# A change to a kernel

A Trainium2 kernel in raw Bass. Each change is traced through the code before it is run; then its result is given, and at the end why.

## The inputs

From the reference program:

~~~python
kernel_name = 'mk_perceiver_d2_seqx_r4_fcc7f2'
~~~

The reference program's inputs, by name, type and shape:

~~~text
x: float32 [32, 64, 256]
ctx_1024: float32 [32, 256, 256]
itok_BxS_0_511: int32 [32, 64]
fside_SxS2_0: float32 [64, 256]
L0_xattn_w_kv_comp: float32 [256, 64]
L0_xattn_w_q_down: float32 [256, 96]
L0_xattn_w_q_up: float32 [96, 1024]
L0_xattn_w_q_rope: float32 [96, 1024]
L0_xattn_w_k_up: float32 [64, 1024]
L0_xattn_w_k_rope: float32 [64, 64]
L0_xattn_w_v_up: float32 [64, 1024]
L0_xattn_w_out: float32 [1024, 256]
L0_attn_W_in: float32 [1024, 256]
L0_attn_conv_w: float32 [512, 4]
L0_attn_conv_b: float32 [512]
L0_attn_W_x: float32 [96, 512]
L0_attn_W_dt: float32 [512, 64]
L0_attn_b_dt: float32 [512]
L0_attn_A_log: float32 [512, 16]
L0_attn_Dp: float32 [512]
L0_attn_W_out: float32 [256, 512]
L0_ffn_gate_w: float32 [64, 256]
L0_ffn_gate_b: float32 [64]
L0_ffn_w1: float32 [64, 176, 256]
L0_ffn_w2: float32 [64, 256, 176]
L0_ffn_w3: float32 [64, 176, 256]
L0_ffn_ws1: float32 [352, 256]
L0_ffn_ws2: float32 [256, 352]
L0_ffn_ws3: float32 [352, 256]
L1_xattn_Wq: float32 [16, 256, 16]
L1_xattn_bq: float32 [16, 16]
L1_xattn_Wk: float32 [16, 256, 16]
L1_xattn_bk: float32 [16, 16]
L1_xattn_Wv: float32 [16, 256, 16]
L1_xattn_bv: float32 [16, 16]
L1_xattn_Wo: float32 [256, 256]
L1_xattn_bo: float32 [256]
L1_attn_Wq: float32 [256, 256]
L1_attn_Wk: float32 [256, 256]
L1_attn_Wv: float32 [256, 256]
L1_attn_Wo: float32 [256, 256]
L1_ffn_w_router: float32 [256, 64]
L1_ffn_b_router: float32 [64]
L1_ffn_we_gate: float32 [64, 256, 128]
L1_ffn_we_up: float32 [64, 256, 128]
L1_ffn_we_down: float32 [64, 128, 256]
L1_ffn_ws_gate: float32 [256, 128]
L1_ffn_ws_up: float32 [256, 128]
L1_ffn_ws_down: float32 [128, 256]
~~~

## The kernel

This version passes the check below. Parts that the changes do not touch are left out, as marked.

~~~python
from contextlib import ExitStack
import numpy as np
import concourse.bass as bass
from concourse import mybir
F32 = mybir.dt.float32
I32 = mybir.dt.int32
U32 = mybir.dt.uint32
BF16 = mybir.dt.bfloat16
F16 = mybir.dt.float16
ALU = mybir.AluOpType
ACT = mybir.ActivationFunctionType
AX_X = mybir.AxisListType.X
P = 128
B, S, D = 32, 64, 256
SK = 256
T = B * S
NT = T // P
KD = D // P
H = 16
# ... lines 20 to 28 left out
E = 64
CAP0, K0, I0, SI0 = 128, 6, 176, 352
K1, F1, NGR, TOPG, RSCALE = 8, 128, 8, 4, 2.5
# ... lines 32 to 34 left out
NB1 = T * K1 // P + E
NSUM = 3
# ... lines 37 to 40 left out
    def sb(self, name, shape, dt=F32):
        return self.ctx.enter_context(self.nc.sbuf_tensor(f"{self.name}_{name}", shape, dt))
# ... lines 43 to 48 left out
def bc(ap, shape):
    return ap.broadcast_to(shape)
# ... lines 51 to 57 left out
        self.bias = st.sb("lnbias", [P, NT])
# ... lines 59 to 108 left out
def in_steps(eng, parts, n, R, order=None):
    lag = len(parts) - 1
    assert n > lag // R
    def step(p, j, begun=lag + 1, over=0):
        for i in order or range(lag + 1):
            a = j + lag - i
            if parts[i] and over <= i < begun:
                parts[i](p + a // R, a % R)
    for j in range(-lag, 0):
        step(0, j, begun=lag + j + 1)
    rounds = n - 1 - (lag - 1) // R if lag else n
    with eng.Fori(0, rounds) as p:
        for j in range(R):
            step(p, j)
    for b in range(R * rounds, R * n):
        step(b // R, b % R, over=lag + b - R * n + 1)
def stage_mla(nc, e, d):
    st = Stage(nc, "a")
    sb, ps, sem = st.sb, st.ps, st.sem
    X, ident = e["X"], e["ident"]
    table = d["key_table"]
# ... lines 130 to 134 left out
    with st.ctx:
# ... lines 136 to 145 left out
        rows = sb("rows", [P, 2, NT])
# ... lines 147 to 158 left out
        xs = sb("xs", [P, 2, D])
# ... lines 160 to 171 left out
        clear = sb("clear", [P, (T + P) * D // (P * NCL)])
# ... lines 173 to 188 left out
        NXL = 4
        ctx_v = d["ctxT"].rearrange("(g b) p k n -> g p b k n", b=2)
        tab_v = table[0:KROWS, :].rearrange("(g j p) c -> g p j c", p=P, j=4)
        with nc.Block() as block:
# ... lines 193 to 236 left out
            def _(a):
# ... lines 238 to 245 left out
                for n in range(NXL):
                    lo, hi = n * NT // NXL, (n + 1) * NT // NXL
# ... lines 248 to 273 left out
            def _(v):
# ... lines 275 to 302 left out
                LAG = 3
# ... lines 304 to 327 left out
        with nc.Block() as block:
# ... lines 329 to 335 left out
            def _(g):
                def gathers(t):
# ... lines 338 to 340 left out
                    for j in range(LOOK):
                        g.indirect_dma_start(out=kg[:, t % KR, j, :], out_offset=None, in_=table[:, :],
                                             in_offset=bass.IndirectOffsetOnAxis(ap=idxt[:, t, j:j + 1], axis=0)
# ... lines 344 to 370 left out
            def _(pe):
                def wo_part(r):
                    if r:
                        pe.wait_ge(sem("wo_copied"), r)
                    for i in range(4):
                        h = 4 * r + i
                        lo = D * (i // 2)
# ... lines 378 to 381 left out
                    pe.wait_ge(sem("xs"), t + 1)
# ... lines 383 to 440 left out
            def _(a):
# ... lines 442 to 447 left out
                    a.activation(xs[:, t % 2, :], X[:, t, :], ACT.Identity, bias=ln.bias[:, t:t + 1], scale=ln.rstd[:, t:t + 1]).then_inc(sem("xs"), 1)
                def rows(t):
# ... lines 450 to 498 left out
            def _(v):
# ... lines 500 to 509 left out
                def sums(t, b):
# ... lines 511 to 513 left out
                    lo = 1 if b else 2
# ... lines 515 to 562 left out
def stage_mamba(nc, e, d):
    st = Stage(nc, "b")
    sb, ps, sem = st.sb, st.ps, st.sem
# ... lines 566 to 571 left out
    with st.ctx:
# ... lines 573 to 580 left out
        xs = sb("xs", [P, 2, D])
# ... lines 582 to 603 left out
        rows = d["bc_rows"]
# ... lines 605 to 634 left out
        with nc.Block() as block:
# ... lines 636 to 654 left out
                        pe.wait_ge(sem("xs"), 4 * g + 2 * r + 2)
# ... lines 656 to 712 left out
                            mm.then_inc(sem("last"), 1)
# ... lines 714 to 724 left out
            def _(a):
# ... lines 726 to 734 left out
                                     ).then_inc(sem("xs"), 1)
# ... lines 736 to 812 left out
                def decay(g, i):
# ... lines 814 to 821 left out
                    for j in range(CQ):
                        n = CQ * nq + j
                        ins = a.activation(dA[:, u % DB, j, :].rearrange("p (b l) -> p b l", b=NB)[:, :, 1:S], dv, ACT.Exp,
                                           scale=A[:, c, n:n + 1])
# ... lines 826 to 844 left out
            def _(q):
# ... lines 846 to 871 left out
                def gated(k):
                    g, c = k // NCH, k % NCH
                    q.wait_ge(sem("y_out"), k + 1)
                    q.wait_ge(sem("gate"), g + 1)
                    q.tensor_tensor(yz[:, c, :], yz[:, c, :], z[:, c, :], ALU.mult).then_inc(sem("yz"), 1)
# ... lines 877 to 886 left out
            def _(v):
# ... lines 888 to 929 left out
                def gated(k):
                    g, c = k // NCH, k % NCH
                    v.wait_ge(sem("h_free"), NQ * (k + 1))
                    v.wait_ge(sem("gate"), g + 1)
                    if g and c == 0:
                        reader_takes(v, "O", g - 1, 3)
                    v.tensor_tensor(yz[:, c, :], z[:, c, :], psy[:, k % 2, :], ALU.mult).then_inc(sem("yz"), 1)
# ... lines 937 to 948 left out
                    v.wait_ge(sem("last"), t // 2 + 1)
# ... lines 950 to 953 left out
def stage_moe(nc, e, d, layer, cross=None):
    st = Stage(nc, f"m{layer}")
    sb, ps, sem = st.sb, st.ps, st.sem
    X, ident = e["X"], e["ident"]
    capped = layer == 0
    K = K0 if capped else K1
    NB_ = E if capped else NB1
    NHB = 2 if capped else 1
    CW = [P, P, HB0 + I0B] if capped else [F1, F1]
# ... lines 963 to 966 left out
    totals = [d[f"y{layer}{n}"] for n in range(NSUM)] if capped else None
    y = None if capped else d["y1"]
    R, XR = 16 if capped else 8, 4
    UNITS = NSB * NG
    FIRST, SECOND = (2, 7) if capped else (2, 4)
# ... lines 972 to 978 stand in the diff
        w2all = None if capped else sb("w2all", [P, E, D])
        w13 = sb("w13", [P, R, KD, sum(CW)]) if capped else None
        w2 = sb("w2", [P, R, NHB, D]) if capped else None
        if not capped:
            oh, sc = sb("oh", [P, NT, K, E], BF16), sb("sc", [P, NT, E])
        x = Stage(nc, f"m{layer}x")
        xs = x.sem
        r = Stage(nc, f"m{layer}r")
        rs = r.sem
        def expert_weights(sp, b, j):
            sp.dma_start(w13[:, j].rearrange("p k i -> p (k i)"), d[f"m{layer}_w13"][bass.ds(b, 1)].rearrange("o p n -> (o p) n")).then_inc(xs("w", j), 16)
            if capped:
                sp.dma_start(w2[:, j, 0, :], d[f"m{layer}_w2"][bass.ds(b, 1), 0:P].rearrange("o p d -> (o p) d")).then_inc(xs("w", j), 16)
                sp.dma_start(w2[HB0:HB0 + I0B, j, 1, :], d[f"m{layer}_w2"][bass.ds(b, 1), P:I0].rearrange("o p d -> (o p) d")).then_inc(xs("w", j), 16)
# ... lines 993 to 1010 left out
        with r.ctx:
            gw, gb = r.sb("gw", [P, KD, E]), r.sb("gb", [P, E])
            iota, ltri, ones = r.sb("iota", [P, E]), r.sb("ltri", [P, P]), r.sb("ones", [P, P])
            iotab = r.sb("iotab", [P, 2])
            line, lineh = r.sb("line", [P, NB1]), r.sb("lineh", [P, NB1], F16)
            tokid = r.sb("tokid", [P, NT], I32)
            tokf = r.sb("tokf", [P, NT])
            nodest, notoken = r.sb("nodest", [P, 1]), r.sb("notoken", [P, 1])
# ... lines 1019 to 1025 stand in the diff
            def room(name, *shape):
                return cross.view(*shape) if capped else r.sb(name, [P, *shape])
            if capped:
                oh, sc = r.sb("oh", [P, NT, K, E], BF16), room("sc", NT, E)
            slotf = r.sb("slotf", [P, NT, K])
            sel = room("sel", NT, E)
            ex = room("ex", NT, E)
            row = r.sb("row", [P, 4, NT])
            top, topi, topf = r.sb("top", [P, NT, 8]), r.sb("topi", [P, NT, 8], U32), r.sb("topf", [P, NT, 8])
            pr = room("pr", HN, K, E)
# ... lines 1036 to 1044 left out
            place = room("place", 2, NT, K)
            slotv = r.sb("slotv", [P, 2, NB_])
            HQ = 16
            atp = r.sb("atp", [P, HQ, P], F16)
            atb = r.sb("atb", [P, HQ, NA], F16)
# ... lines 1050 to 1053 left out
            table = psc[:, 0:8, :].rearrange("p t e -> p (t e)")[:, 0:NA]
# ... lines 1055 to 1058 left out
                return [psT[n][:, :] for n in range(2)]
            def by_scalar(n):
                return n % 3 != 2 if capped else n % 3 == 2
            def act_count(n):
# ... lines 1063 to 1069 stand in the diff
                def _(sp):
                    for dst, src in LOADS:
                        sp.dma_start(dst, src).then_inc(rs("weights"), 16)
# ... lines 1073 to 1082 left out
                    if capped:
                        sp.wait_ge(rs("scores"), 2)
                        sp.dma_start(xn[:, D:D + E].rearrange("(t p) e -> p t e", p=P), sc[:, :, :]).then_inc(rs("scores_stored"), 16)
# ... lines 1086 to 1092 left out
                def _(pe):
# ... lines 1094 to 1121 left out
                    for n in range(2):
                        for k in range(K):
                            pe.wait_ge(rs("oh"), K * n + k + 1)
# ... lines 1125 to 1135 left out
                    for n in range(NT * K):
                        pe.wait_ge(rs("at", n % HQ), n // HQ + 1)
                        if by_scalar(n):
                            pe.wait_ge(rs("at_act"), act_count(n) + 1)
                        pe.matmul(table, atp[:, n % HQ, :], atb[:, n % HQ, :], start=(n == 0), stop=(n == NT * K - 1)
                                  ).then_inc(rs("at_used"), 1)
                def exps(a, n):
                    q = slice(HN * n, HN * n + HN)
                    if capped:
                        a.wait_ge(rs("shifted"), n + 1)
                        a.activation(ex[:, q, :], sc[:, q, :], ACT.Exp).then_inc(rs("exp"), 1)
                    else:
                        a.wait_ge(rs("logits"), HN * n + HN)
                        a.activation(ex[:, q, :], psc[:, q, :], ACT.Exp, scale=-1.0).then_inc(rs("exp"), 1)
                @block.scalar
                def _(a):
# ... lines 1152 to 1160 left out
                    for n in range(NT * K):
# ... lines 1162 to 1164 left out
                        if n >= HQ:
                            a.wait_ge(rs("at_used"), n - HQ + 1)
                        if capped:
                            if t % HN == 0:
                                a.wait_ge(rs("oh"), K * (t // HN) + k + 1)
                            a.activation(atb[:, n % HQ, :], oh[:, t, k, :], ACT.Copy, scale=tokf[:, t:t + 1]).then_inc(rs("at_act"), 1)
                        else:
                            m = act_count(n)
                            a.wait_ge(rs("far"), 1)
                            if m >= 2:
# ... lines 1175 to 1181 stand in the diff
                    def step(ins):
                        n_step[0] += 1
                        ins.then_inc(rs("chain"), 1)
                        v.wait_ge(rs("chain"), n_step[0])
# ... lines 1186 to 1190 left out
                    def chosen(n):
                        q, tiles = slice(HN * n, HN * n + HN), range(HN * n, HN * n + HN)
                        NE, NQ = [P, HN, E], [P, HN, NGR]
                        if capped:
                            v.wait_ge(rs("logits"), HN * n + HN)
                            step(v.tensor_reduce(row[:, 0, q], psc[:, q, :], AX_X, ALU.max))
                            v.tensor_tensor(sc[:, q, :], psc[:, q, :], bc(row[:, 0, q, None], NE), ALU.subtract).then_inc(rs("shifted"), 1)
# ... lines 1198 to 1200 left out
                            v.tensor_tensor(sc[:, q, :], ex[:, q, :], bc(row[:, 2, q, None], NE), ALU.mult).then_inc(rs("scores"), 1)
# ... lines 1202 to 1234 left out
                        for k in range(K):
                            v.tensor_tensor(oh[:, q, k, :], bc(iota[:, None, :], NE), bc(topf[:, q, k:k + 1], NE), ALU.is_equal).then_inc(rs("oh"), 1)
                    ln.vector_stats(v)
                    for t in range(XR):
                        normed(t)
                    v.wait_ge(rs("weights"), W_ALL)
# ... lines 1241 to 1251 stand in the diff
                    chosen(1)
                    NE = [P, NT, E]
                    step(v.memset(before[:, 0, :], 0.0))
# ... lines 1255 to 1259 left out
                    if not capped:
# ... lines 1261 to 1271 left out
                        v.tensor_scalar(ebc[:, :], ebc[:, :], float(E - 1), None, ALU.min).then_inc(rs("ebc"), 1)
                    shared_gated(v, FIRST, gate_up(FIRST)[1])
                    for n in range(2):
                        q = slice(HN * n, HN * n + HN)
                        for k in range(K):
                            ins = v.tensor_tensor(pr[:, :, k, :], oh[:, q, k, :], sel[:, q, :], ALU.mult)
                        step(ins)
                        step(v.tensor_reduce(slotf[:, q, :], pr[:, :, :, :], AX_X, ALU.add))
                        for m in range(FIRST + 1 + 2 * n, min(FIRST + 3 + 2 * n, SECOND)):
                            shared_gated(v, m, gate_up(m)[1])
# ... lines 1282 to 1288 stand in the diff
                        v.wait_ge(rs("block"), 1)
                        step(v.tensor_copy(place[:, :, :, :], sloti[:, :, :, :]))
                        v.tensor_scalar(far[:, :, :], place[:, 1, :, :], -1.0, None, ALU.mult).then_inc(rs("far"), 1)
                    for t in range(NT):
                        for k in range(K):
# ... lines 1294 to 1305 stand in the diff
                        step(v.tensor_copy(ebrow[:, :], psT[0][0:1, 0:NB_]))
                    v.wait_ge(rs("at_used"), NT * K)
# ... lines 1308 to 1315 stand in the diff
            xb = x.sb("xb", [P, R, D + E if capped else D])
            xe = x.sb("xe", [P, 2, KD, P])
            sg, hT = x.sb("sg", [P, 2, NHB, P]), x.sb("hT", [P, 2, NHB, P])
            yb = cross.area[:, 0:R * D].rearrange("p (j d) -> p j d", j=R) if capped else x.sb("yb", [P, R, D])
# ... lines 1320 to 1324 left out
            if capped:
                cross.for_queries(x)
                cross.bias = sg[0:1, 0].rearrange("p a n -> p (a n)")
                ln2 = RowStats(x, e)
                xs2 = sgs[:, :, :].rearrange("p a (b d) -> p (a b) d", d=D)
# ... lines 1330 to 1343 stand in the diff
                return (R // 2) * p + j // 2
            with nc.Block() as block:
                @block.sync
                def _(sp):
                    def weights(p, j):
                        b = R * p + j
# ... lines 1350 to 1358 stand in the diff
                    with sp.Fori(0, NR - 1) as p:
# ... lines 1360 to 1369 stand in the diff
                            if g >= RB:
                                sp.wait_ge(xs("summed"), NSUM * (g - RB + 1))
                            for s in range(NSUM):
                                if g == 0:
                                    n = (NB_ - NSUM + s) % NSUM
                                    sp.wait_ge(xs("y_added", n), 16 * len(range(n, NB_, NSUM)))
# ... lines 1376 to 1383 stand in the diff
                def _(g):
                    def rows(b):
                        j, n = b % R, b // R
                        if n:
                            g.wait_ge(xs("yb", b % 2), (b - R) // 2 + 1)
                            if capped:
                                g.wait_ge(xs("y_added", (b - R) % NSUM), 16 * ((b - R) // NSUM + 1))
                        g.indirect_dma_start(out=xb[:, j, :], out_offset=None, in_=xn,
                                             in_offset=bass.IndirectOffsetOnAxis(ap=tok[:, b:b + 1], axis=0)).then_inc(xs("xb", j), 16)
# ... lines 1393 to 1418 stand in the diff
                        u = j % 2
                        pe.wait_ge(xs("xb", j), 16 * (p + 1))
                        pe.wait_ge(xs("xe", u), used(p, j))
# ... lines 1422 to 1424 left out
                    def hidden(p, j):
                        u = j % 2
                        pe.wait_ge(xs("w", j), (48 if capped else 16) * (p + 1))
                        pe.wait_ge(xs("xe", u), used(p, j) + 1)
                        pe.wait_ge(xs("hT", u), used(p, j))
                        for n in range(len(CW)):
                            lo = sum(CW[:n])
# ... lines 1432 to 1435 left out
                    def output(p, j):
                        u = j % 2
                        pe.wait_ge(xs("hT", u), used(p, j) + 1)
                        pe.wait_ge(xs("yb", u), used(p, j))
# ... lines 1440 to 1451 left out
                    def shared_output(t):
# ... lines 1453 to 1455 left out
                        else:
                            pe.wait_ge(xs("xe" if t < 2 else "yb", t % 2), NB_ // 2)
# ... lines 1458 to 1467 left out
                    def bias_row():
# ... lines 1469 to 1472 left out
                        mm.then_inc(cs("bias"), 1)
                        pe.wait_ge(cs("bias_out"), 1)
                        pe.matmul(pbb, cross.one[:, :], cross.bias, start=True, stop=True).then_inc(cs("bias_rows"), 1)
# ... lines 1476 to 1499 left out
                def _(a):
                    def rows(p, j):
                        u = j % 2
                        a.wait_ge(xs("turned", u), used(p, j) + 1)
                        a.wait_ge(xs("h_done", u), used(p, j))
                        a.activation(xe[:, u].rearrange("p k n -> p (k n)"), psx[u][:, 0:D], ACT.Copy).then_inc(xs("xe", u), 1)
                    def gate(p, j):
                        u = j % 2
                        a.wait_ge(xs("h_done", u), used(p, j) + 1)
                        a.wait_ge(xs("hT", u), used(p, j))
# ... lines 1510 to 1518 left out
                    def normed(t):
                        if t >= 4:
                            a.wait_ge(cs("x_turned"), t - 3)
                        a.activation(xs2[:, t % 4, :], X[:, t, :], ACT.Identity, bias=ln2.bias[:, t:t + 1], scale=ln2.rstd[:, t:t + 1]).then_inc(cs("xs"), 1)
                    def turned(t):
                        a.wait_ge(cs("x_turned"), t + 1)
                        a.activation(xnT[:, :, P * t:P * t + P], flat[t % 2][:, 0:D].rearrange("p (k n) -> p k n", k=KD), ACT.Copy).then_inc(cs("xnT"), 1)
                    def queries(g, f):
                        a.wait_ge(cs("q_done", f), g + 1)
                        a.activation(cross.qT[:, f, GT * g:GT * g + GT], pgu[f][:, :], ACT.Identity, bias=cross.bq[:, f:f + 1]).then_inc(cs("q_out", f), 1)
                    if capped:
                        a.wait_ge(cs("weights"), cross.W_ALL)
                        a.wait_ge(cs("bias"), 1)
                        a.activation(cross.bias, pb, ACT.Copy).then_inc(cs("bias_out"), 1)
# ... lines 1533 to 1550 left out
                def _(v):
                    def gated(p, j):
                        u = j % 2
                        v.wait_ge(xs("sg", u), used(p, j) + 1)
                        v.wait_ge(xs("y_done", u), used(p, j))
                        ins = v.tensor_tensor(hT[:, u, 0, :], sg[:, u, 0, :], psh[u][:, 1, :], ALU.mult)
                        if capped:
                            q = slice(HB0, HB0 + I0B)
                            ins = v.tensor_tensor(hT[q, u, 1, :], sg[q, u, 1, :], psh[u][q, 2, :], ALU.mult)
                        ins.then_inc(xs("hT", u), 1)
                    def outputs(p, j):
                        u = j % 2
                        v.wait_ge(xs("y_done", u), used(p, j) + 1)
                        if capped:
                            v.tensor_scalar(yb[:, j, :], psyy[u][:, 0:D], xb[:, j, bass.ds(R * p + j + D, 1)], None, ALU.mult).then_inc(xs("yb", u), 1)
                        else:
                            v.wait_ge(xs("y_stored", j), 16 * p)
                            v.tensor_copy(yb[:, j, :], psyy[u][:, 0:D]).then_inc(xs("yb", u), 1)
                    def step(ins):
                        n_step[0] += 1
                        ins.then_inc(xs("chain"), 1)
                        v.wait_ge(xs("chain"), n_step[0])
# ... lines 1573 to 1579 stand in the diff
                        v.wait_ge(xs("out"), t + 1)
                        v.tensor_tensor(X[:, t, :], X[:, t, :], pso[t % 4][:, 0:D], ALU.add).then_inc(xs("x_added"), 1)
                    def totals_added(g):
                        xg = X[:, 4 * g:4 * g + 4, :]
                        v.wait_ge(xs("x_added"), 4 * g + 4)
                        v.wait_ge(xs("yg", g % RB), 16 * NSUM * (g // RB + 1))
                        for s in range(NSUM):
                            v.tensor_tensor(xg, xg, yg[:, g % RB, s, :, :], ALU.add).then_inc(xs("summed"), 1)
                            if s == 0 and g:
                                ln2.vector_group_bias(v, g - 1)
                            v.wait_ge(xs("summed"), NSUM * g + s + 1)
# ... lines 1591 to 1601 left out
                            totals_added(g)
                        ln2.vector_group_bias(v, NG - 1)
                    else:
# ... lines 1605 to 1625 stand in the diff
                                ins.then_inc(xs("acc"), 1)
                                v.wait_ge(xs("acc"), (K - 1) * t + k + 1)
                        ins.then_inc(xs("yg_used", u), 1)
class CrossInputs:
    F2, CB = 2, 3
    def __init__(self, st):
        sb, F2 = st.sb, self.F2
        self.st, self.sem = st, st.sem
        self.used = 0
# ... lines 1635 to 1640 left out
        self.used = 0
    def view(self, *shape):
        n = int(np.prod(shape))
        flat = self.area[:, self.used:self.used + n]
# ... lines 1645 to 1671 left out
def stage_cross(nc, e, d, cross):
    st = cross.st
    sb, ps, sem = st.sb, st.ps, st.sem
    X, ident = e["X"], e["ident"]
    F2, HP, NR = cross.F2, H // 2, 4
# ... lines 1677 to 1691 left out
    with nc.Block() as block:
# ... lines 1693 to 1699 left out
        def _(g):
# ... lines 1701 to 1707 left out
            def probs(b, h):
                g.wait_ge(sem("rsum"), 2 * b + h + 1)
                half = s[:, b % 2, 4 * h:4 * h + 4, :]
                g.tensor_tensor(half, half, bc(rs_[:, b % 2, 4 * h:4 * h + 4, None], [P, 4, SK]), ALU.mult).then_inc(sem("probs"), 1)
# ... lines 1712 to 1722 left out
        def _(pe):
# ... lines 1724 to 1756 left out
            def outputs(b):
                for n in range(2):
                    pe.wait_ge(sem("pT", n), 2 * b + 2)
                pe.wait_ge(sem("v_out"), b + 1)
                if b:
                    pe.wait_ge(sem("taken"), b)
                if b // 2:
                    pe.wait_ge(sem("x_added"), b // 2)
                for f in range(F2):
                    for t in range(2):
                        for r in range(NR):
                            lo = f * P + 32 * r
                            mm = pe.matmul(psO[32 * r:32 * r + 32, f * P:(f + 1) * P], val[:, b % VB, t, lo:lo + 32], pT[:, b % 2, 2 * r + f, t, :],
                                           start=(t == 0), stop=(t == 1))
                mm.then_inc(sem("o_done"), 1)
# ... lines 1772 to 1845 left out
        def _(v):
            def scores(b, h):
# ... lines 1848 to 1854 left out
                half = slice(4 * h, 4 * h + 4)
                v.tensor_scalar(nm[:, b % 2, half], mx[:, b % 2, half], -ISC, None, ALU.mult).then_inc(sem("nm"), 1)
            def sums(b, h):
                v.wait_ge(sem("exp"), 2 * b + h + 1)
                half = slice(4 * h, 4 * h + 4)
# ... lines 1860 to 1911 left out
def stage_self(nc, e, d):
    st = Stage(nc, "s")
    sb, ps, sem = st.sb, st.ps, st.sem
    X, ident = e["X"], e["ident"]
    F2, HP, NR = 2, H // 2, 4
    ISC = float(HK) ** -0.5
    SB, VB = 3, 4
    with st.ctx:
# ... lines 1920 to 1923 left out
        xs = sb("xs", [P, 2, D])
# ... lines 1925 to 1946 left out
        with nc.Block() as block:
# ... lines 1948 to 1993 left out
            def _(pe):
                pe.wait_ge(sem("weights"), W_ALL)
                def rows(t):
                    pe.wait_ge(sem("xs"), t + 1)
# ... lines 1998 to 2051 left out
                def outputs(t):
                    for h in range(2):
                        pe.wait_ge(sem("pT", h), t + 1)
                    pe.wait_ge(sem("val"), t + 1)
                    if t:
                        pe.wait_ge(sem("taken"), t)
                    for b in range(2):
                        for f in range(F2):
                            for r in range(NR):
                                lo = f * P + 32 * r
                                mm = pe.matmul(psO[32 * r:32 * r + 32, b, f].rearrange("p h n -> p (h n)"), val[:, t % VB, b, lo:lo + 32], pT[:, t % 2, 2 * r + f, :],
                                               start=True, stop=True)
                    mm.then_inc(sem("o_done"), 1)
# ... lines 2065 to 2097 left out
            def _(a):
# ... lines 2099 to 2104 left out
                    a.activation(xs[:, t % 2, :], X[:, t, :], ACT.Identity, bias=ln.bias[:, t:t + 1], scale=ln.rstd[:, t:t + 1]).then_inc(sem("xs"), 1)
                def rows(t):
# ... lines 2107 to 2149 left out
            def _(v):
# ... lines 2151 to 2164 left out
                def masked(t):
# ... lines 2166 to 2168 left out
                    v.tensor_tensor(s[:, t % SB].rearrange("p r f b k -> p r (f b) k"), psS[:, :, 0:4 * S].rearrange("p r (o k) -> p r o k", k=S),
                                    bc(causal[:, None, None, :], [P, NR, 4, S]), ALU.add).then_inc(sem("masked"), 1)
                    v.wait_ge(sem("masked"), t + 1)
                    v.tensor_reduce(mx[:, t % SB, 0, :], heads(t), AX_X, ALU.max).then_inc(sem("max"), 1)
                def sums(t):
                    v.wait_ge(sem("exp"), t + 1)
                    v.tensor_reduce(mx[:, t % SB, 1, :], heads(t), AX_X, ALU.add).then_inc(sem("sum"), 1)
                    v.wait_ge(sem("sum"), t + 1)
                    v.reciprocal(mx[:, t % SB, 2, :], mx[:, t % SB, 1, :]).then_inc(sem("rsum"), 1)
# ... lines 2178 to 2218 left out
def build(nc, d, out, stages):
    ctx = ExitStack()
    with ctx:
        X = ctx.enter_context(nc.sbuf_tensor("X", [P, NT, D], F32))
# ... lines 2223 to 2229 left out
def rope_tables(pos, dim, base=10000.0):
    half = dim // 2
# ... lines 2232 to 2235 left out
def layout(i):
# ... lines 2237 to 2263 left out
    f["b_wx"] = c(i["L0_attn_W_x"].T.reshape(NCH, P, DTR + 2 * NST).transpose(1, 0, 2))
    f["b_wdt"] = c(i["L0_attn_W_dt"].T)
    f["b_bdt"] = c(i["L0_attn_b_dt"].reshape(NCH, P).T)
    f["b_alog"] = c(i["L0_attn_A_log"].reshape(NCH, P, NST).transpose(1, 0, 2))
    f["b_dp"] = c(i["L0_attn_Dp"].reshape(NCH, P).T)
    f["b_wout"] = c(i["L0_attn_W_out"].T.reshape(NCH, P, D).transpose(1, 0, 2))
    f["iota_e"] = np.arange(E, dtype=np.float32)
    f["iota_n"] = np.arange(NB1, dtype=np.float32)
# ... lines 2272 to 2277 stand in the diff
        return w.reshape(KD, P, -1).transpose(1, 0, 2)
    f["m0_gw"], f["m0_gb"] = c(by_row(i["L0_ffn_gate_w"].T)), c(i["L0_ffn_gate_b"])
    w1, w3 = (i[f"L0_ffn_{n}"].reshape(E, I0, KD, P).transpose(0, 3, 2, 1) for n in ("w1", "w3"))
    gap = np.zeros((E, P, KD, HB0 - I0B), np.float32)
    f["m0_w13"] = c(np.concatenate([w1[..., :P], w3[..., :P], w1[..., P:], gap, w3[..., P:]], -1).reshape(E, P, -1))
    f["m0_w2"] = c(i["L0_ffn_w2"].transpose(0, 2, 1))
    w1, w3 = (i[f"L0_ffn_{n}"].reshape(SI0, KD, P).transpose(2, 1, 0) for n in ("ws1", "ws3"))
    f["m0_ws13"] = c(np.stack([w1, w3], 2))
# ... lines 2286 to 2304 left out
    for n in "qk":
        w = i[f"L1_attn_W{n}"]
        f[f"s_w{n}"], f[f"s_w{n}s"] = c(by_row(w.T)), c(by_row(w[swap].T))
    f["s_wv"], f["s_wo"] = c(by_row(i["L1_attn_Wv"].T)), c(by_row(i["L1_attn_Wo"].T))
    cs, sn = rope_tables(np.arange(S), HK)
    f["s_cos"], f["s_sin"] = c(np.tile(cs.T, (P // HK, 1))), c(np.tile(sn.T, (P // HK, 1)))
    f["s_causal"] = np.where(np.arange(S)[None, :] > np.arange(P)[:, None] % S, NEG, 0.0).astype(np.float32)
    return f
# ... lines 2313 to 2319 stand in the diff
    nc = bacc.Bacc("TRN2", target_bir_lowering=False, num_devices=1)
    arrays = layout({k: np.asarray(v) for k, v in inputs.items()})
    d = {n: nc.dram_tensor(f"in_{n}", a.shape, mybir.dt.from_np(a.dtype), kind="ExternalInput").ap()
# ... lines 2323 to 2325 left out
    out = nc.dram_tensor("out_x", [T, D], F32, kind="ExternalOutput").ap()
# ... lines 2327 to 2329 left out
~~~

## The check

Each version is built for the chip and then run in the instruction-level simulator with its race detector on. The run must end, and the outputs must be finite and agree with the reference within bounds. A version can fail by a data race, a semaphore race, a deadlock, NaN or inf, wrong values, a read of memory that it has not written, or a refusal by the build. The simulator fills memory that was never written with NaN and refuses most reads of bytes that still belong to an earlier tile. The race detector takes semaphore waits and drains, with what follows from them, as order. Queue order serves between TensorE's matmuls and transposes, except in the row-tile case below; on another engine it does not order a compute instruction's write after an earlier compute instruction's read, whatever the distance. It also counts as data races, when nothing orders them, two engines on one PSUM bank and 32-partition quadrant, reads included; two matmuls from different row tiles of one tiling mode into one bank and quadrant; and two Pool instructions in which different Q7 cores both read or both write the same 16 partitions, the cores being counted from each operand's start partition. A wait on an engine's compute instruction covers its earlier compute instructions. Most reads of SBUF or PSUM bytes last written under another tensor's name are refused, padding included.

## Change 1, to the kernel above

~~~diff
--- before.py
+++ after.py
@@ -972,7 +972,6 @@
     with st.ctx:
         tok, dest = sb("tok", [P, NB_], U32), sb("dest", [P, NB_], U32)
         ebrow = sb("ebrow", [1, NB_], U32)
-        gslot = None if capped else sb("gslot", [P, NT, K], U32)
         ws13, ws2 = sb("ws13", [P, KD, 2, SI]), sb("ws2", [P, NSB, D])
         xnT = sb("xnT", [P, KD, T])
         sgs, hs = sb("sgs", [P, 2, GT]), sb("hs", [P, NSB, T])
@@ -1019,7 +1018,7 @@
             NA = NB_
             HN = NT // 2
             if not capped:
-                far, ntok = r.sb("far", [P, NT, K]), r.sb("ntok", [P, NT])
+                far, tokv, ntok = (r.sb(n, [P, NT, K]) for n in ("far", "tokv", "ntok"))
                 dist = r.sb("dist", [P, 2, NB_])
             ln = RowStats(r, e)
             xr = r.sb("xr", [P, XR, D])
@@ -1063,7 +1062,7 @@
                 return sum(by_scalar(i) for i in range(n))
             LOADS = [(gw[:, :, :], d[f"m{layer}_gw"]), (gb[:, :], d[f"m{layer}_gb"].partition_broadcast(P)),
                      (iota[:, :], d["iota_e"].partition_broadcast(P)), (ltri[:, :], d["ltri"]), (ones[:, :], d["ones"]),
-                     (line[:, :], d["iota_n"].partition_broadcast(P)), (iotab[:, :], d["iota_b"]), (tokid[:, :], d["tokid"])]
+                     (line[:, :], d["iota_n"].partition_broadcast(P)), (iotab[:, :], d["iota_b"]), (tokid[:, :], d["tokid"]) if capped else (tokv[:, :, :], d["tokv"])]
             W_ALL = 16 * len(LOADS)
             with nc.Block() as block:
                 @block.sync
@@ -1175,7 +1174,7 @@
                                 a.wait_ge(rs("at_act"), m - 1)
                             a.activation(dist[:, m % 2, :], line[:, 0:NB_], ACT.Abs, bias=far[:, t, k:k + 1]).then_inc(rs("dist"), 1)
                             a.wait_ge(rs("dist"), m + 1)
-                            a.activation(atb[:, n % HQ, :], dist[:, m % 2, :], ACT.Relu, bias=tokf[:, t:t + 1], scale=ntok[:, t:t + 1]).then_inc(rs("at_act"), 1)
+                            a.activation(atb[:, n % HQ, :], dist[:, m % 2, :], ACT.Relu, bias=tokv[:, t, k:k + 1], scale=ntok[:, t, k:k + 1]).then_inc(rs("at_act"), 1)
                 @block.vector
                 def _(v):
                     n_step = [0]
@@ -1241,11 +1240,14 @@
                     v.tensor_copy(ltrib[:, :], ltri[:, :])
                     v.tensor_copy(onesb[:, :], ones[:, :])
                     v.tensor_copy(lineh[:, :], line[:, :])
-                    v.tensor_scalar(nodest[:, :], iotab[:, 0:1], float(T + 1), None, ALU.add)
-                    v.tensor_scalar(notoken[:, :], iotab[:, 0:1], 1.0, None, ALU.add)
-                    step(v.tensor_copy(tokf[:, :], tokid[:, :]))
-                    if not capped:
-                        step(v.tensor_scalar(ntok[:, :], tokf[:, :], -1.0, None, ALU.mult))
+                    if capped:
+                        v.tensor_scalar(nodest[:, :], iotab[:, 0:1], float(T + 1), None, ALU.add)
+                        v.tensor_scalar(notoken[:, :], iotab[:, 0:1], 1.0, None, ALU.add)
+                        step(v.tensor_copy(tokf[:, :], tokid[:, :]))
+                    else:
+                        v.tensor_scalar(nodest[:, :], iotab[:, 0:1], float(T * K - (K - 1) * T // 2 + T // 2), None, ALU.add)
+                        v.tensor_scalar(notoken[:, :], iotab[:, 0:1], float(T // 2), None, ALU.add)
+                        step(v.tensor_scalar(ntok[:, :, :], tokv[:, :, :], -1.0, None, ALU.mult))
                     for t in range(XR, NT):
                         normed(t)
                     chosen(0)
@@ -1282,7 +1284,6 @@
                     if capped:
                         step(v.tensor_copy(place[:, 0, :, :], slotf[:, :, :]))
                     else:
-                        v.tensor_copy(gslot[:, :, :], slotf[:, :, :])
                         step(v.tensor_copy(sloti[:, 0, :, :], slotf[:, :, :]))
                         v.tensor_single_scalar(sloti[:, 1, :, :], sloti[:, 0, :, :], 7, ALU.arith_shift_right).then_inc(rs("block"), 1)
                         step(v.tensor_single_scalar(sloti[:, 0, :, :], sloti[:, 0, :, :], P - 1, ALU.bitwise_and))
@@ -1294,12 +1295,15 @@
                             n = K * t + k
                             if n >= HQ:
                                 v.wait_ge(rs("at_used"), n - HQ + 1)
-                            ins = v.tensor_scalar(atp[:, n % HQ, :], lineh[:, 0:P], place[:, 0, t, k:k + 1], None, ALU.is_equal)
+                            if capped or t < HN:
+                                ins = v.tensor_scalar(atp[:, n % HQ, :], lineh[:, 0:P], place[:, 0, t, k:k + 1], None, ALU.is_equal)
+                            else:
+                                ins = v.tensor_scalar(atp[:, n % HQ, :], lineh[:, 0:P], place[:, 0, t, k:k + 1], -1.0, ALU.is_equal, ALU.mult)
                             if not by_scalar(n):
                                 if capped:
                                     ins = v.tensor_scalar(atb[:, n % HQ, :], oh[:, t, k, :], tokf[:, t:t + 1], None, ALU.mult)
                                 else:
-                                    ins = v.tensor_scalar(atb[:, n % HQ, :], lineh[:, 0:NB_], place[:, 1, t, k:k + 1], tokf[:, t:t + 1], ALU.is_equal, ALU.mult)
+                                    ins = v.tensor_scalar(atb[:, n % HQ, :], lineh[:, 0:NB_], place[:, 1, t, k:k + 1], tokv[:, t, k:k + 1], ALU.is_equal, ALU.mult)
                             ins.then_inc(rs("at", n % HQ), 1)
                     if not capped:
                         v.wait_ge(rs("ebt"), 1)
@@ -1308,8 +1312,29 @@
                     v.tensor_scalar(slotv[:, 1, :], table, 0.0, notoken[:, 0:1], ALU.is_equal, ALU.mult).then_inc(rs("empty"), 1)
                     step(v.tensor_scalar(slotv[:, 0, :], table, 0.0, nodest[:, 0:1], ALU.is_equal, ALU.mult))
                     v.wait_ge(rs("empty"), 1)
-                    step(v.scalar_tensor_tensor(tok[:, :], slotv[:, 1, :], -1.0, table, ALU.add, ALU.add))
-                    step(v.scalar_tensor_tensor(dest[:, :], slotv[:, 0, :], -1.0, table, ALU.add, ALU.add))
+                    if capped:
+                        step(v.scalar_tensor_tensor(tok[:, :], slotv[:, 1, :], -1.0, table, ALU.add, ALU.add))
+                        step(v.scalar_tensor_tensor(dest[:, :], slotv[:, 0, :], -1.0, table, ALU.add, ALU.add))
+                    else:
+                        flat = ex[:, :, :].rearrange("p t e -> p (t e)")
+                        late, size, plane, mask, more = (flat[:, NB_ * n:NB_ * n + NB_] for n in range(5))
+                        v.tensor_scalar(late, table, 0.0, None, ALU.is_lt).then_inc(rs("late"), 1)
+                        step(v.tensor_copy(mask, table))
+                        step(v.scalar_tensor_tensor(size, mask, -1.0, mask, ALU.mult, ALU.max))
+                        v.wait_ge(rs("late"), 1)
+                        step(v.tensor_scalar(plane, late, float(K * T // 2), None, ALU.mult))
+                        for bit in (4, 2, 1):
+                            rows = float(bit * T // 2)
+                            step(v.tensor_scalar(mask, size, float(T // 2 >> (bit - 1)), rows, ALU.is_lt, ALU.mult))
+                            v.scalar_tensor_tensor(more, mask, (2 ** bit - 1) / rows, size, ALU.mult, ALU.mult).then_inc(rs("more"), 1)
+                            step(v.tensor_tensor(plane, plane, mask, ALU.add))
+                            v.wait_ge(rs("more"), 3 - bit // 2)
+                            step(v.tensor_tensor(size, size, more, ALU.add))
+                        v.tensor_tensor(plane, plane, size, ALU.add).then_inc(rs("plane"), 1)
+                        step(v.scalar_tensor_tensor(mask, late, float(T // 2), size, ALU.mult, ALU.add))
+                        v.wait_ge(rs("plane"), 1)
+                        step(v.scalar_tensor_tensor(tok[:, :], slotv[:, 1, :], float(-T // 2), mask, ALU.add, ALU.add))
+                        step(v.scalar_tensor_tensor(dest[:, :], slotv[:, 0, :], float(-T // 2), plane, ALU.add, ALU.add))
         with x.ctx:
             if not capped:
                 w13 = x.sb("w13", [P, R, KD, sum(CW)])
@@ -1330,14 +1355,15 @@
                 flat = [q.rearrange("p a n -> p (a n)") for q in psh]
                 pb, pbb, cs = flat[0][0:1, 0:D], flat[1][:, 0:D], cross.sem
                 AHEAD = 12
-            NR, LAG = NB_ // R, 12
+            NR, LAG = NB_ // R, 12 if capped else 5
             EARLY, LATE = (range(SECOND, SECOND + 3), range(SECOND + 3, UNITS)) if capped else ((), ())
             RB = 3
             if capped:
                 yg = w13[:, :, :, :].rearrange("p r k i -> p (r k i)")[:, 0:RB * NSUM * 4 * D].rearrange("p (r s q d) -> p r s q d", r=RB, s=NSUM, q=4)
             else:
                 yg = x.sb("yg", [P, RB, K, D])
-                pr = w13[:, :, :, :].rearrange("p r k i -> p (r k i)").rearrange("p (t k e) -> p t k e", k=K, e=E)
+                pr = yg[:, :, :, :].rearrange("p u k d -> p (u k d)")[:, 0:HN * K * E].rearrange("p (t k e) -> p t k e", k=K, e=E)
+                planes = y[0:K * T, :].rearrange("(h k p) d -> h k p d", h=2, k=K)
                 row = x.sb("row", [P, 2, NT])
                 wts = x.sb("wts", [P, NT, K])
             def used(p, j):
@@ -1350,9 +1376,9 @@
                         if not capped:
                             b = sp.value_load(ebrow[0:1, bass.ds(b, 1)], min_val=0, max_val=E - 1)
                         expert_weights(sp, b, j)
-                    def store(p, j):
-                        sp.wait_ge(xs("yb", j % 2), used(p, j) + 1)
-                        sp.dma_start(y.rearrange("(b p) d -> b p d", p=P)[bass.ds(R * p + j, 1)].rearrange("o p d -> (o p) d"), yb[:, j, :]).then_inc(xs("y_stored", j), 16)
+                    def token_rows(t):
+                        half, lo = t // HN, P * (t % HN)
+                        sp.dma_start(yg[:, t % RB, :, :], planes[half, :, lo:lo + P, :].rearrange("k p d -> p k d")).then_inc(xs("yg", t % RB), 16)
                     if not capped:
                         for j in range(R):
                             weights(0, j)
@@ -1360,10 +1386,6 @@
                         for j in range(R):
                             sp.wait_ge(xs("y_done", j % 2), used(p, j) + 1)
                             weights(p + 1, j)
-                            if not capped:
-                                store(p, j)
-                    for j in () if capped else range(R):
-                        store(NR - 1, j)
                     if capped:
                         cross.load(sp, d)
                         for g in range(NG):
@@ -1376,8 +1398,15 @@
                                 sp.dma_start(yg[:, g % RB, s, :, :], totals[(NB_ - NSUM + s) % NSUM].rearrange("(t p) d -> p t d", p=P)[:, 4 * g:4 * g + 4, :]).then_inc(xs("yg", g % RB), 16)
                         sp.wait_ge(cs("weights"), cross.W_ALL)
                     else:
+                        for j in range(R):
+                            sp.wait_ge(xs("y_stored", j), 16 * NR)
+                        sp.wait_ge(xs("weighed"), 1)
+                        for t in range(RB):
+                            token_rows(t)
                         for t in range(NT):
                             sp.wait_ge(xs("yg_used", t % RB), t // RB + 1)
+                            if t + RB < NT:
+                                token_rows(t + RB)
                             sp.dma_start(d["out"][P * t:P * t + P, :], X[:, t, :]).then_inc(xs("stored"), 16)
                         sp.wait_ge(xs("stored"), 16 * NT)
                 @block.gpsimd
@@ -1393,26 +1422,20 @@
                     def outputs(b):
                         s, n = b % NSUM, b // NSUM
                         g.wait_ge(xs("yb", b % 2), b // 2 + 1)
+                        if not capped:
+                            g.indirect_dma_start(out=y, out_offset=bass.IndirectOffsetOnAxis(ap=dest[:, b:b + 1], axis=0), in_=yb[:, b % R, :],
+                                                 in_offset=None).then_inc(xs("y_stored", b % R), 16)
+                            return
                         if n:
                             g.wait_ge(xs("y_added", s), 16 * n)
                         g.indirect_dma_start(out=totals[s], out_offset=bass.IndirectOffsetOnAxis(ap=dest[:, b:b + 1], axis=0), in_=yb[:, b % R, :],
                                              in_offset=None, compute_op=ALU.add).then_inc(xs("y_added", s), 16)
                     for b in range(NB_):
                         rows(b)
-                        if capped and b >= LAG:
+                        if b >= LAG:
                             outputs(b - LAG)
-                    for b in range(NB_ - LAG, NB_) if capped else ():
+                    for b in range(NB_ - LAG, NB_):
                         outputs(b)
-                    if not capped:
-                        for j in range(R):
-                            g.wait_ge(xs("y_stored", j), 16 * NR)
-                    for t in () if capped else range(NT):
-                        u, n = t % RB, t // RB
-                        if n:
-                            g.wait_ge(xs("yg_used", u), n)
-                        for k in range(K):
-                            g.indirect_dma_start(out=yg[:, u, k, :], out_offset=None, in_=y,
-                                                 in_offset=bass.IndirectOffsetOnAxis(ap=gslot[:, t, k:k + 1], axis=0)).then_inc(xs("yg", u), 16)
                 @block.tensor
                 def _(pe):
                     def turn(p, j):
@@ -1573,7 +1596,30 @@
                     n_step = [0]
                     for m in EARLY:
                         shared_gated(v, m, pgu[1])
-                    in_steps(v, [gated, outputs], NR, R)
+                    def chosen_scores(t):
+                        step(v.tensor_tensor(pr[:, t % HN, :, :], oh[:, t, :, :], bc(sc[:, t, None, :], [P, K, E]), ALU.mult))
+                    def chosen_weights(t):
+                        step(v.tensor_reduce(wts[:, t, :], pr[:, t % HN, :, :], AX_X, ALU.add))
+                    def normed_weights():
+                        step(v.tensor_reduce(row[:, 0, :], wts[:, :, :], AX_X, ALU.add))
+                        step(v.tensor_scalar(row[:, 0, :], row[:, 0, :], 1e-20, None, ALU.add))
+                        step(v.reciprocal(row[:, 1, :], row[:, 0, :]))
+                        step(v.tensor_scalar(wts[:, :, :], wts[:, :, :], RSCALE, None, ALU.mult))
+                        v.tensor_tensor(wts[:, :, :], wts[:, :, :], bc(row[:, 1, :, None], [P, NT, K]), ALU.mult).then_inc(xs("weighed"), 1)
+                    if capped:
+                        in_steps(v, [gated, outputs], NR, R)
+                    else:
+                        EVERY, FROM = 4, 16
+                        gated(0, 0)
+                        for b in range(NB_):
+                            if b + 1 < NB_:
+                                gated((b + 1) // R, (b + 1) % R)
+                            outputs(b // R, b % R)
+                            m = (b - FROM) // EVERY
+                            if b >= FROM and b % EVERY == 0 and m < 2 * NT:
+                                (chosen_weights if m % 2 else chosen_scores)(m // 2)
+                            if b == FROM + EVERY * 2 * NT:
+                                normed_weights()
                     def shared_added(t):
                         if t % 2 == 0 and t // 2 < len(LATE):
                             shared_gated(v, LATE[t // 2], pgu[1])
@@ -1605,21 +1651,9 @@
                         for t in range(NT):
                             shared_added(t)
                         v.wait_ge(xs("x_added"), NT)
-                    if not capped:
-                        for n in range(2):
-                            q = slice(HN * n, HN * n + HN)
-                            for k in range(K):
-                                ins = v.tensor_tensor(pr[:, :, k, :], oh[:, q, k, :], sc[:, q, :], ALU.mult)
-                            step(ins)
-                            step(v.tensor_reduce(wts[:, q, :], pr[:, :, :, :], AX_X, ALU.add))
-                        step(v.tensor_reduce(row[:, 0, :], wts[:, :, :], AX_X, ALU.add))
-                        step(v.tensor_scalar(row[:, 0, :], row[:, 0, :], 1e-20, None, ALU.add))
-                        step(v.reciprocal(row[:, 1, :], row[:, 0, :]))
-                        step(v.tensor_scalar(wts[:, :, :], wts[:, :, :], RSCALE, None, ALU.mult))
-                        step(v.tensor_tensor(wts[:, :, :], wts[:, :, :], bc(row[:, 1, :, None], [P, NT, K]), ALU.mult))
                     for t in () if capped else range(NT):
                         u, n = t % RB, t // RB
-                        v.wait_ge(xs("yg", u), 16 * K * (n + 1))
+                        v.wait_ge(xs("yg", u), 16 * (n + 1))
                         for k in range(K):
                             ins = v.scalar_tensor_tensor(X[:, t, :], yg[:, u, k, :], wts[:, t, k:k + 1], X[:, t, :], ALU.mult, ALU.add)
                             if k < K - 1:
@@ -2272,6 +2306,8 @@
     f["slot_base"] = np.arange(E, dtype=np.float32) * CAP0
     f["iota_b"] = c(np.arange(2 * P, dtype=np.float32).reshape(2, P).T)
     f["tokid"] = c(np.arange(1, T + 1, dtype=np.int32).reshape(NT, P).T)
+    half = np.arange(T).reshape(NT, P).T % (T // 2) + T // 2
+    f["tokv"] = c((half[:, :, None] * 0.5 ** np.arange(K1)).astype(np.float32))
     f["ltri"] = np.triu(np.ones((P, P), np.float32), 1)
     f["ones"] = np.ones((P, P), np.float32)
     def by_row(w):
@@ -2313,7 +2349,7 @@
 STAGES = [stage_mla, stage_mamba, stage_moe0_cross, stage_self, stage_moe1]
 SCRATCH = {"key_table": ([KROWS + B, KVC + RD], F32), "bc_rows": ([NG, 2 * NST, GT], F32),
            "xn0": ([T, D + E], F32), "xn1": ([T, D], F32),
-           **{f"y0{n}": ([T + P, D], F32) for n in range(NSUM)}, "y1": ([NB1 * P, D], F32)}
+           **{f"y0{n}": ([T + P, D], F32) for n in range(NSUM)}, "y1": ([T * K1 + P, D], F32)}
 def kernel(**inputs):
     import concourse.bacc as bacc
     from concourse.bass_utils import run_bass_kernel_spmd
~~~

### Trace

1. Hunks in order.
- `gslot` is removed.
- `far`, `tokv`, `ntok` become [P, NT, K]; the last load is `tokv` when not capped.
- ACT's Relu takes its bias and scale per (t, k).
- `nodest`, `notoken` and `ntok` get new constants.
- `gslot`'s copy is removed.
- `atp` takes a factor of -1.0 for t >= HN; `atb` uses `tokv`.
- A decode over five slices of `ex` writes `tok` and `dest`, with semaphores `late`, `more`, `plane`.
- LAG is 5 when not capped; `pr` moves onto `yg`; `planes` views `y`.
- SP loses `store` and gains `token_rows`.
- Pool scatters `yb` to `y` through `dest` and loses the `gslot` gathers.
- Vector's block loop is unrolled with the weight work inside it; the late weight block is removed, and the `yg` wait drops the factor K.
- `layout` adds `tokv`; `y1` becomes [T*K1 + P, D].

2. Sizes: T=2048, K=8, NT=16, HN=8, E=64, NB_=192, R=8, NR=24. `half` is [128, 16] with values 1024..2047. `tokv` is [128, 16, 8], which matches the tile. The DMA is one of eight loads as before, so `W_ALL` stays 128. Vector passes `rs("weights"), W_ALL` before `ntok`. ACT passes `rs("far"), 1`, an increment made after `ntok`'s step, so both operands are ready for ACT.

3. Is the encoding exact in fp16? An 11-bit integer times 2^-k, k up to 7, is exact. ACT gives Relu(tokv - tokv*dist): tokv at dist 0 and at most 0 from dist 1 on. A filled slot has one nonzero product, so `table` is ±(1024 + token%1024)*2^-k, negative for t >= 8.

4. Decode of a filled slot. `mask` copies `table` to SBUF, so `size = max(-mask, mask)` takes no PSUM tensor. Bit 4 tests size < 128, true exactly for k >= 4. `more` is then 15*size, and size is multiplied by 16. Bit 2 tests < 512 and multiplies by 4; bit 1 tests < 1024 and multiplies by 2. `plane` becomes 8192*late + 1024*k, plus size. `dest` subtracts 1024, giving 8192*late + 1024*k + token%1024. `tok` is 1024*late + size - 1024, the token. Both are right.

5. Decode of an empty slot. Size is 0 and all three masks fire, so plane = 4096+2048+1024 = 7168. `nodest` is p + 16384 - 7168 + 1024 = p + 10240. `dest` = p + 10240 - 1024 + 7168 = p + 16384. `y1` has 16512 rows, so this is in bounds. `tok` = p + 1024 - 1024 = p. Every empty slot on partition p, in whatever block, therefore names the same row 16384 + p.

6. Same-engine hazards in the decode. `more` is awaited at 1, 2, 3 for bits 4, 2, 1, before `size` is overwritten. After `more` has read it, `mask` is rewritten only after that wait, and `plane`'s update is a step. `late` is awaited before it is read, and `plane` before `dest`. Five slices use 960 of the 1024 floats of `ex`. That tile is written in this stage under the same name, and Vector's later steps cover its earlier uses that are printed.

7. Vector's loop. `gated(0, 0)`, then `gated(b+1)` and `outputs(b)`, is the order the lag of one in `in_steps` gave. At b=16 m=0 and at b=140 m=31; at b=144 `normed_weights` runs, inside 192. `pr` needs 8*8*64 = 4096 of `yg`'s 6144 floats. The last weight instruction raises `weighed`, which SP awaits before loading `yg`, so the two uses of `yg` are ordered.

8. Can it deadlock? Vector's `outputs(b)` waits for slot j's scatter of b-8. Pool issues that scatter after `rows(b-3)`, which needs `yb` of b-11. At b=8 the scatter of block 0 follows `rows(5)`, which needs no wait. At b=191, block 183's scatter follows `rows(188)`, needing block 180's `yb`. No cycle appears.

9. The final reads. SP waits each `y_stored` at 16*24 = 384 and then loads three tiles. For t it waits `yg_used` before `token_rows(t+3)`. Vector's 16*(n+1) counts one DMA per load. `planes[half, :, lo:lo+128]` has the rows of step 4, and every one of the 16384 is written. Values and lifetimes close.

10. Are the scatters ordered among themselves? Pool's code is `g.wait_ge(xs("yb", b % 2), b // 2 + 1)`, then `indirect_dma_start(out=y, ...)`, then `return`. The return skips `g.wait_ge(xs("y_added", s), 16 * n)`, which separates scatters into one total on the capped path. `y_stored` is awaited only in Vector's `outputs`, for the same slot, so block b is ordered after b-8. Between b and b-1 through b-7 no wait lies on a scatter's completion. The Trainium skill's DMA page says two DMAs on the same queue are not ordered, and that only the completion semaphore orders them.

11. Do they touch the same bytes? There are 16384 assignments in 192 blocks of 128, a capacity of 24576 slots, so 8192 slots are always empty. Padding takes at most 127 slots for each of 64 experts, 8128 in all. At least 64 slots therefore lie outside the experts' blocks, so the last block is wholly unused. By step 5 it writes rows 16384..16511. With ordinary routing about half of each expert's last block is padding, which leaves about 32 unused blocks in a row. Blocks 190 and 191 then write the same 128 rows of `y`, with block 190's completion awaited by nothing before block 191 is issued. No one reads these rows, so values are unharmed, yet two unordered writes to the same DRAM bytes remain. A detector that takes the whole of `out=y` as written sees the overlap for every adjacent pair.

12. Ranking. Arithmetic, bounds, waits and operand rules close. What stands is the write-write overlap of neighbouring scatters in `y`'s spare rows, present on every schedule. The doubt is whether the detector follows DRAM rows written through an index, since the result itself would agree. The forecast is a data race in DRAM.

Verdict before the run: it fails with a data race (chance of passing: 43 in 100).

### Result

The version failed with a data race.

~~~text
RaceCondition: Single-core race (core 0)
WRITE(scratch_y1) without proper synchronization with prior op WRITE(scratch_y1) that updates m1x_y_stored7 to 16, but this WRITE only waited on m1x_y_stored7 >= 0 since its last clear or decrement (112 increments before that are not counted). Both are SDMA packets (numbered per (queue, engine) ring, over the whole run, in the order their producers registered them): prior is packet #212 on SWDGE queue 0 (qPoolDynamic) engine 8; current is packet #214 on SWDGE queue 0 (qPoolDynamic) engine 8: same ring (engine 8), but no packet from #212 up to (not including) #214 carries DMB or WB, and a bit o [cut]
Prior Instruction I-18912 :  PL DMACopy out=[dt.float32@scratch_y1_set:[[256, 16512], [1, 256]]] in=[dt.float32@m1x_yb_set+1792:[[2048, 128], [1, 256]], dt.uint32@m1_dest_set+7:[[192, 128], [1, 1]], R[Pool_last_index_18910]] queue=qPoolDynamic mode=Copy oob_is_err=True cce_op=AluOpType.bypass single_packet=False ant_dge_precooked=False  update:S[m1x_y_stored7]+=16
Current Instruction I-18920 :  PL DMACopy out=[dt.float32@scratch_y1_set:[[256, 16512], [1, 256]]] in=[dt.float32@m1x_yb_set:[[2048, 128], [1, 256]], dt.uint32@m1_dest_set+8:[[192, 128], [1, 1]], R[Pool_last_index_18918]] queue=qPoolDynamic mode=Copy oob_is_err=True cce_op=AluOpType.bypass single_packet=False ant_dge_precooked=False  update:S[m1x_y_stored0]+=16
~~~

## Trying a fix

Step 11 found it, with step 10: `y_stored7` and `y_stored0`, `dest+7` and `dest+8`, are the scatters of blocks 7 and 8, packets #212 and #214 on engine 8. The message is cut. Empty slots need rows of their own; waits would serialise the scatters.

~~~diff
--- before.py
+++ after.py
@@ -1335,4 +1335,6 @@
                         v.wait_ge(rs("plane"), 1)
                         step(v.scalar_tensor_tensor(tok[:, :], slotv[:, 1, :], float(-T // 2), mask, ALU.add, ALU.add))
+                        step(v.tensor_scalar(more, line[:, 0:NB_], float(P), nodest[:, 0:1], ALU.mult, ALU.add))
+                        step(v.scalar_tensor_tensor(slotv[:, 0, :], size, 0.0, more, ALU.is_equal, ALU.mult))
                         step(v.scalar_tensor_tensor(dest[:, :], slotv[:, 0, :], float(-T // 2), plane, ALU.add, ALU.add))
         with x.ctx:
@@ -2350,5 +2352,5 @@
 SCRATCH = {"key_table": ([KROWS + B, KVC + RD], F32), "bc_rows": ([NG, 2 * NST, GT], F32),
            "xn0": ([T, D + E], F32), "xn1": ([T, D], F32),
-           **{f"y0{n}": ([T + P, D], F32) for n in range(NSUM)}, "y1": ([T * K1 + P, D], F32)}
+           **{f"y0{n}": ([T + P, D], F32) for n in range(NSUM)}, "y1": ([T * K1 + NB1 * P, D], F32)}
 def kernel(**inputs):
     import concourse.bacc as bacc
~~~

An empty slot of block b on partition p now names row 16384 + 128*b + p, at most 40959 of 40960 rows, so no two scatters share a row. `size` is 0 only for empty slots, and each new instruction is a step. The remaining risk is a detector that takes the whole of `y` as written; a first report at blocks 7 and 8 rather than 0 and 1 speaks against that. The larger `y1` is a smaller risk. Chance of passing: 83 in 100.

The patched version passed the check.

The run confirms that the report goes once each empty slot has a row of its own; the patched version was not run on a chip. This cures the fault: no scatters share a row, and no wait was added between them. It gives up space, as `y1` grows from 16512 to 40960 rows, and empty slots are still written. The printed capped scatters need no mending: each after the first into a total awaits `y_added` for the earlier scatters into that total.

## Why change 1 failed

The rule is on the Trainium skill's DMA page: one queue does not order a DMA's write after an earlier DMA's write, and the order that a kernel author has is an awaited completion. Within one ring a later write does come after an earlier read, but here both are writes. Before the change the removed `store` wrote disjoint 128-row blocks of `y`, so nothing had to order the stores.

On a chip the order would be just as open, but `planes` reads only `y[0:K * T, :]`, so the spare bytes reach no output. Only the checker objects.

The trace in hindsight. The forecast was right. Step 5 (every empty slot on p names row 16384 + p) and step 10 (no completion wait among neighbouring scatters) decided it.

Step 10 has false words: "`y_stored` is awaited only in Vector's `outputs`". SP also awaits it, at 16 * 24 = 384, as step 9 says; that wait comes after all scatters and orders none of them. Step 1 has two slips that decide nothing: `far` was [P, NT, K] already, and `ntok` keeps its factor -1.0 and only reads `tokv` in place of `tokf`.

Step 11 illustrates with blocks 190 and 191 by assuming ordinary routing and block-padded experts, whose lines are partly left out; the run met blocks 7 and 8.

The doubt in step 12 is settled: the patched version keeps the whole `out=y` and adds no wait between scatters, so the detector follows the indexed rows.

To carry over. When plain stores to disjoint rows become scatters through an index, work out which row the padding slots name. If several scatters share it, look for a completion wait between them, even where nobody reads that row.
